# A change to a kernel

A Trainium2 kernel in Tile. Each change is traced through the code before it is run; then its result is given, and at the end why.

## The inputs

From the reference program:

~~~python
kernel_name = 'mk_gnn_preln_d1_gnn_r8_1a2732'
def setup_inputs(seed: int=0):
    np.random.seed(seed)
    _w = jnp.asarray
    def _rec_inputs():
        import jax
        import jax.numpy as jnp
        _gk = jax.random.key(seed)
        x = -0.0001394 + 0.9999 * jax.random.normal(jax.random.fold_in(_gk, 1), (6250, 768), jnp.float32)
        src = jax.random.randint(jax.random.fold_in(_gk, 2), (100000,), 0, 6250, jnp.int32)
        dst = jax.random.randint(jax.random.fold_in(_gk, 3), (100000,), 0, 6250, jnp.int32)
        _o = jnp.argsort(dst, stable=True)
        src = src[_o]
        dst = dst[_o]
        return (x, src, dst)
    x, src, dst = _rec_inputs()
    def _L0_gnn_setup():
        import jax, jax.numpy as jnp
        import numpy as np
        N = 6250
        E = 200000
        IN_DIM = 768
        HID = 256
        OUT_DIM = 768
        HEADS = 4
        NEG_SLOPE = 0.2
        def gat_conv(x, src, dst, W, a_src, a_dst, bias, heads):
            n = x.shape[0]
            h = (x @ W).reshape(n, heads, -1)
            alpha_s = (h * a_src[None]).sum(-1)
            alpha_d = (h * a_dst[None]).sum(-1)
            e = jax.nn.leaky_relu(alpha_s[src] + alpha_d[dst], NEG_SLOPE)
            m = jax.ops.segment_max(e, dst, num_segments=n)
            e = jnp.exp(e - m[dst])
            denom = jax.ops.segment_sum(e, dst, num_segments=n)
            alpha = e / (denom[dst] + 1e-16)
            out = jax.ops.segment_sum(h[src] * alpha[:, :, None], dst, num_segments=n)
            return out.reshape(n, -1) + bias
        key = jax.random.key(seed)
        ks = jax.random.split(key, 12)
        C1 = HID // HEADS
        x = jax.random.normal(ks[0], (N, IN_DIM), dtype=jnp.float32)
        edge_index = jax.random.randint(ks[1], (2, E), 0, N, dtype=jnp.int64)
        sc = lambda f: 1.0 / np.sqrt(f)
        W1 = jax.random.normal(ks[2], (IN_DIM, HEADS * C1), jnp.float32) * sc(IN_DIM)
        a_src1 = jax.random.normal(ks[3], (HEADS, C1), jnp.float32) * sc(C1)
        a_dst1 = jax.random.normal(ks[4], (HEADS, C1), jnp.float32) * sc(C1)
        b1 = jnp.zeros((HEADS * C1,), jnp.float32)
        W2 = jax.random.normal(ks[5], (HID, HID), jnp.float32) * sc(HID)
        a_src2 = jax.random.normal(ks[6], (1, HID), jnp.float32) * sc(HID)
        a_dst2 = jax.random.normal(ks[7], (1, HID), jnp.float32) * sc(HID)
        b2 = jnp.zeros((HID,), jnp.float32)
        Wm1 = jax.random.normal(ks[8], (HID, HID), jnp.float32) * sc(HID)
        bm1 = jnp.zeros((HID,), jnp.float32)
        Wm2 = jax.random.normal(ks[9], (HID, OUT_DIM), jnp.float32) * sc(HID)
        bm2 = jnp.zeros((OUT_DIM,), jnp.float32)
        return {'x': x, 'edge_index': edge_index, 'W1': W1, 'a_src1': a_src1, 'a_dst1': a_dst1, 'b1': b1, 'W2': W2, 'a_src2': a_src2, 'a_dst2': a_dst2, 'b2': b2, 'Wm1': Wm1, 'bm1': bm1, 'Wm2': Wm2, 'bm2': bm2}
    _L0_gnn_all = _L0_gnn_setup()
    _L0_gnn_in = {k: v for k, v in _L0_gnn_all.items() if k in ('W1', 'a_src1', 'a_dst1', 'b1', 'W2', 'a_src2', 'a_dst2', 'b2', 'Wm1', 'bm1', 'Wm2', 'bm2')}
    del _L0_gnn_all
    return {'x': x, 'src': src, 'dst': dst, 'L0_gnn_W1': _L0_gnn_in['W1'], 'L0_gnn_a_src1': _L0_gnn_in['a_src1'], 'L0_gnn_a_dst1': _L0_gnn_in['a_dst1'], 'L0_gnn_b1': _L0_gnn_in['b1'], 'L0_gnn_W2': _L0_gnn_in['W2'], 'L0_gnn_a_src2': _L0_gnn_in['a_src2'], 'L0_gnn_a_dst2': _L0_gnn_in['a_dst2'], 'L0_gnn_b2': _L0_gnn_in['b2'], 'L0_gnn_Wm1': _L0_gnn_in['Wm1'], 'L0_gnn_bm1': _L0_gnn_in['bm1'], 'L0_gnn_Wm2': _L0_gnn_in['Wm2'], 'L0_gnn_bm2': _L0_gnn_in['bm2']}
~~~

## The kernel

This version passes the check below. Parts that the changes do not touch are left out, as marked.

~~~python
from contextlib import ExitStack
from types import SimpleNamespace
import concourse.bass as bass
import concourse.tile as tile
from concourse import mybir
from concourse.bass import ds
from concourse.masks import make_identity
from concourse._compat import with_exitstack
F32 = mybir.dt.float32
BF16 = mybir.dt.bfloat16
I32 = mybir.dt.int32
AF = mybir.ActivationFunctionType
ALU = mybir.AluOpType
AX = mybir.AxisListType
P = 128
# ... lines 16 to 23 left out
NT = -(-N // P)
NQ = 4 * NT
TPG = 4
NG = NQ
# ... lines 28 to 36 left out
TPC = 8
# ... lines 38 to 42 left out
SOON_AT = {2 * g + 1: i for i, g in enumerate(SOON_GROUP)}
# ... lines 44 to 49 left out
NEXT_AT = {2 * g + 1: i for i, g in enumerate(NEXT_GROUP)}
# ... lines 51 to 53 left out
STEPS_AT = {t: [8 * t + 19 + k for k in (1, 2, 5, 8, 11, 14)] for t in range(NT - 2)}
# ... lines 55 to 79 left out
):
# ... lines 81 to 83 left out
    def pool(name, bufs, **kw):
        return ctx.enter_context(tc.tile_pool(name=name, bufs=bufs, **kw))
# ... lines 86 to 88 left out
    ps = edges_stack.enter_context(tc.tile_pool(name="ps", bufs=2, space=bass.MemoryType.PSUM))
# ... lines 90 to 92 left out
    ident = const.tile([P, P], F32, name="ident")
    make_identity(nc, ident)
# ... lines 95 to 109 left out
    both_ps = ps.tile([P, 4 * P], F32, name="iota_ps", bufs=1)
# ... lines 111 to 138 left out
    for layer, H in heads.items():
        table[layer] = dram.tile([NT * P, TW[layer]], F32, name=f"table{layer}")
        sd[layer] = const.tile([P, NT, 2 * H], F32, name=f"sd{layer}")
    def with_scores(ps, wp, W, WT, A, K, H, name):
# ... lines 143 to 145 left out
        scores_in(ps, w, *loaded, K, H)
# ... lines 147 to 153 left out
    def scores_in(ps, w, wt, a, K, H, tag="e", bufs=None):
        nc.vector.tensor_copy(w[:, :, HID:], scores(ps, wt, a, K, H, tag, bufs))
    def scores(ps, wt, a, K, H, tag, bufs):
        p = ps.tile([P, K, 2 * H], F32, name="aps", tag=tag, **({"bufs": bufs} if bufs else {}))
# ... lines 158 to 162 left out
    def in_parts(eng, parts, f, a, b):
        eng.tensor_copy(parts[0], f)
        eng.tensor_sub(a, f, parts[0])
        eng.tensor_copy(parts[1], a)
        eng.tensor_sub(b, a, parts[1])
        eng.tensor_copy(parts[2], b)
# ... lines 169 to 183 left out
    def edge_places(ones):
        dst_i = ones.tile([P, NET], I32, name="dst_i")
        dri = ones.tile([NCH, CH], I32, name="dri")
        for to, of in ((src_i, src_cols), (dst_i, dst_cols), (dri, dst_rows)):
            nc.sync.dma_start(to, of)
            for _ in range(4):
# ... lines 190 to 199 left out
        for _ in range(13):
            yield
        drm = ones.tile([NCH, CH], BF16, name="drm")
        nc.scalar.activation(dst_f, dst_i, AF.Copy)
        yield
        for d, to in ((dst_i, dcol), (dri, drm)):
            nc.vector.tensor_scalar(d, d, PAD_DST | P - 1, None, ALU.bitwise_and)
            yield
            nc.scalar.activation(to, d, AF.Copy)
# ... lines 209 to 218 left out
    gp = edges_stack.enter_context(tc.tile_pool(name="gathered", bufs=AHEAD + 2))
# ... lines 220 to 226 left out
        return gp.tile([P, TPG, max(TW.values())], F32, name="G")[:, :, :TW[layer]]
    def pair_in(layer):
        if half_free[layer]:
            return half_free[layer].pop()
        G = rows_in(layer)
# ... lines 232 to 243 left out
    def soon_places(k):
# ... lines 245 to 247 left out
        of = src_i[:, first:first + step * n].rearrange("p (n s) -> p n s", s=step)[:, :, :2]
        ok = soon_ok[:, k, :n]
        nc.vector.tensor_tensor(ok, of, soon_end[:, k, :n].unsqueeze(2).to_broadcast([P, n, 2]), ALU.is_lt)
        nc.vector.tensor_tensor(soon_i[:, k, :n], of, ok, ALU.mult)
# ... lines 252 to 259 left out
    def soon_away(held):
        for i in list(soon_G)[:max(len(soon_G) - held, 0)]:
            nc.sync.dma_start(soon_d[i], soon_G.pop(i).rearrange("p t c -> p (t c)"))
# ... lines 263 to 277 left out
    def present(pool, ok):
        d = pool.tile([P, P], F32, name="present", bufs=2)
        nc.scalar.activation(d, ident, AF.Copy, scale=ok)
        return d
    def soon_missing(pool, G, k):
        if 0 <= k < 2 * len(SOON):
            i, t = divmod(k, 2)
            there, hit = SOON[i], soon_hit.pop(k)
            assert not any(T in renewed for T in range(there, NT))
            d = present(pool, soon_ok[:, i % 2, i // 2, t:t + 1])
            soon_p[k] = ps.tile([P, TW[1]], F32, name="missing1", tag="n")
# ... lines 289 to 291 left out
    def soon_whole(G, k):
        if 0 <= k < 2 * len(SOON):
            i, t = divmod(k, 2)
            nc.scalar.activation(G[soon_pair[i] // 2][:, 2 + t], soon_p.pop(k), AF.Copy)
# ... lines 296 to 300 left out
    def next_places(i):
        of = src_i[:, 2 * next_pair[i]:2 * next_pair[i] + 2]
        nc.vector.tensor_scalar(next_ok[:, i], of, float(NEXT[i] * P), None, ALU.is_lt)
        nc.vector.tensor_tensor(next_i[:, i], of, next_ok[:, i], ALU.mult)
# ... lines 305 to 311 left out
    def next_away():
        for i in range(len(NEXT)):
            nc.sync.dma_start(next_d[i], next_G.pop(i))
# ... lines 315 to 326 left out
    def next_missing(pool, G, i, t):
        there, hit = NEXT[i], next_hit.pop((i, t))
        d = present(pool, next_ok[:, i, t:t + 1])
        next_p[i, t] = ps.tile([P, TW[2]], F32, name="missing2", tag="n")
# ... lines 331 to 334 left out
    def next_whole(G, i, t):
        nc.scalar.activation(G[next_pair[i] // 2][:, 2 + t], next_p.pop((i, t)), AF.Copy)
    def next_steps(g, pool, G):
        for i, at in enumerate(NEXT_GROUP):
            if g == at - 10:
                next_sources(pool, i)
            for t in range(2):
                first = at - 6 + 4 * t
# ... lines 343 to 349 left out
    with tc.tile_pool(name="w1p", bufs=1) as wp, tc.tile_pool(name="x1", bufs=6) as xp, \
            tc.tile_pool(name="wk1", bufs=3) as wk, tc.tile_pool(name="once", bufs=1) as ones:
        xs, xTs, means, cents, rs = {}, {}, {}, {}, {}
        def fetch_x(i):
            xs[i], _ = load_x(xp, i)
# ... lines 355 to 359 left out
        def moments(i):
            xt = xs[i] if i in TURNED else xs.pop(i)
# ... lines 362 to 371 left out
        def spread_means(i):
            mv, rstd = means[i]
            if i in TURNED:
                c = wk.tile([P, KI, P], F32, name="cent", bufs=2)
                nc.vector.tensor_scalar(c.rearrange("p k n -> p (k n)"), xs.pop(i), mv[:, 0:1], 0.0,
                                        ALU.subtract, ALU.max)
                half = KI // 2
                turned = [ps.tile([P, half, P], F32, name="x_ps", tag=tag, bufs=1)
                          for tag in ("factors", "parts")]
                for k in range(KI):
                    nc.tensor.transpose(turned[k // half][:, k % half], c[:, k], ident)
                means[i] = turned, rstd
                return
            m_ps = ps.tile([P, P], F32, name="mean_ps", tag="n")
            nc.tensor.transpose(m_ps, mv[:, 0:1].to_broadcast([P, P]), ident)
            means[i] = m_ps, rstd
        def centre(i):
            m_ps, rstd = means.pop(i)
            if i in TURNED:
                r = wk.tile([P, KI, P], F32, name="r", bufs=2)
                for k, half in enumerate(m_ps):
                    n = half.shape[1]
                    nc.scalar.activation(r[:, k * n:k * n + n], half, AF.Copy)
# ... lines 395 to 397 left out
            nc.vector.tensor_sub(c, xTs.pop(i), m_ps.unsqueeze(1).to_broadcast([P, KI, P]))
# ... lines 399 to 401 left out
        def features1(i):
            r, rstd = rs.pop(i)
            h_ps = ps.tile([P, HID + 8], F32, name="h_ps", tag="o", bufs=3)
# ... lines 405 to 410 left out
        def keep1(i, h_ps, rstd):
            row = kept[i]
            nc.scalar.activation(heads_row(row)[:, :, :HID // 4],
                                 h_ps[:, :HID].rearrange("p (h c) -> p h c", h=4), AF.Copy, scale=rstd)
            if i >= BARE:
                nc.scalar.activation(sd[1][:, i], h_ps[:, HID:], AF.Copy, scale=rstd)
                powers(row[:, RW[1]:RW[1] + 4], row[:, RW[1] + 4:], sd[1][:, i, :4])
        def halve(of, a1b):
            ha = wk.tile([P, 8, HID // 4], F32, name="ha", bufs=2)
            nc.gpsimd.tensor_tensor(ha.rearrange("p (k h) c -> p k h c", k=2),
                                    of.unsqueeze(1).to_broadcast([P, 2, 4, HID // 4]), a1b, ALU.mult)
            for n in (HID // 8, HID // 16):
                hb = wk.tile([P, 8, n], F32, name=f"ha{n}", bufs=2 if n > 16 else 6)
                nc.gpsimd.tensor_tensor(hb, ha[:, :, :n], ha[:, :, n:], ALU.add)
                ha = hb
            return ha
        def scores1(i):
            nc.vector.tensor_reduce(sd[1][:, i], halves.pop(i), AX.X, ALU.add)
# ... lines 429 to 434 left out
        warm_ps = ps.tile([P, 4 * P], F32, name="warm_ps", tag="o", bufs=3)
        def warm(n):
            for _ in range(n):
# ... lines 438 to 450 left out
        def spread_a1():
            p = ps.tile([P, 4 * P], F32, name="a1_ps", tag="o", bufs=3)
            for k in range(4):
                nc.tensor.transpose(p[:, k * P:(k + 1) * P], a1c[:, k:k + 1].to_broadcast([P, P]), ident)
# ... lines 455 to 461 left out
        for i in range(NT):
            h = features1(i)
            if i == 0:
                a1_ps = spread_a1()
                centre(1)
                nc.scalar.activation(a1b.rearrange("p k h c -> p (k h c)"), a1_ps, AF.Copy)
# ... lines 468 to 490 left out
            if 3 <= i < 3 + KI // 2:
                for k in range(2 * i - 6, 2 * i - 4):
                    nc.vector.tensor_reduce(w1[:, k, HID:], score_w[k], AX.X, ALU.add)
            if BARE <= i < 2 * BARE:
                scores1(i - BARE)
            keep1(i, *h)
            if 4 <= i < BARE + 4:
                halves[i - 4] = halve(heads_row(kept[i - 4])[:, :, :HID // 4], a1b)
            if BARE < i <= 2 * BARE:
                store1(i - BARE - 1)
            if BARE < i <= SOON_FROM - 3:
                store1(i - 1)
            if i >= SOON_FROM - 3:
                store1(i)
                soon_rows(i + 1)
                soon_away(SOON_HELD)
            if i >= 4:
                next(pieces, None)
    def prepare(wk, layer, H):
        win = wk.tile([P, NG + 4, 3 * H if layer == 1 else 1], BF16 if layer == 1 else F32, name="win")
        own = wk.tile([P, NT, H], F32, name="own")
        with tc.tile_pool(name=f"prep{layer}", bufs=1) as tmp:
            return prepared(tmp, layer, H, win, own)
    def prepared(wk, layer, H, win, own):
        s, d = sd[layer][:, :, :H], sd[layer][:, :, H:]
        rho = wk.tile([P, NT, H], F32, name="rho")
        nc.scalar.activation(rho, d, AF.Exp, scale=SLOPE - 1.0)
        if layer == 1:
            parts = wk.tile([P, NT, H, 3], BF16, name="parts")
            nc.vector.tensor_copy(parts[:, :, :, 0], rho)
            r1 = wk.tile([P, NT, H], F32, name="r1")
            nc.vector.tensor_sub(r1, rho, parts[:, :, :, 0])
            nc.vector.tensor_copy(parts[:, :, :, 1], r1)
            r2 = wk.tile([P, NT, H], F32, name="r2")
            nc.vector.tensor_sub(r2, r1, parts[:, :, :, 1])
            nc.vector.tensor_copy(parts[:, :, :, 2], r2)
            pv = parts.rearrange("p n h k -> p n (h k)").unsqueeze(2)
        else:
            pv = rho.unsqueeze(2)
        for q in range(4):
            r = slice(32 * q, 32 * q + 32)
            to = win[r, q:q + NG].rearrange("p (n j) k -> p n j k", j=4)
            of = pv[r].to_broadcast([32, NT, 4, win.shape[2]])
            if q % 2:
                nc.scalar.activation(to, of, AF.Copy)
            else:
                nc.vector.tensor_copy(to, of)
        nc.vector.memset(win[64:96, 0:2], 0.0)
        nc.vector.memset(win[96:128, 0:3], 0.0)
        nc.vector.memset(win[0:32, NG:NG + 4], 0.0)
        e1 = wk.tile([P, NT, H], F32, name="e1")
        nc.scalar.activation(e1, s, AF.Exp)
        e2 = wk.tile([P, NT, H], F32, name="e2")
        nc.scalar.activation(e2, s, AF.Exp, scale=SLOPE)
        v = wk.tile([P, NT, H], F32, name="v")
        nc.vector.tensor_mul(v, e2, rho)
        nc.vector.tensor_max(own, v, e1)
        nc.vector.tensor_reduce(flags[:, layer - 1:layer], sd[layer].rearrange("p n k -> p (n k)"),
                                AX.X, ALU.max, apply_absolute_value=True)
        return SimpleNamespace(win=win, own=own)
    drow, mask = {}, {}
    at_end = []
    def rest(n):
        k = 0
        while k < (1 if at_end else n):
            k += 1
            yield 1
    def fetch_rows(r):
        if r < NET // 16:
            drow[r] = rowsp.tile([P, 16 * P], BF16, name="drow")
            nc.sync.dma_start(drow[r], bcast(dmod_d, 16 * P, r * 16 * P))
    def layer_edges(layer, H, node, pre, matched, pre_pool):
        C = HID // H
        with tc.tile_pool(name=f"eg{layer}", bufs=6) as eg, \
                tc.tile_pool(name=f"hw{layer}", bufs=4 if layer == 1 else 11) as hwp, \
                tc.tile_pool(name=f"sum{layer}", bufs=4) as sums, \
                tc.tile_pool(name=f"sm{layer}", bufs=4) as sm:
            G, hot, e_ps, o_ps = {}, {}, {}, {}
            parts = {}
            if layer == 1:
                bank = ps.tile([P, 4 * P], F32, name="factors", tag="factors", bufs=1)
                factors, rest_ps = bank[:, :2 * 16 * 3 * H], bank[:, 2 * 16 * 3 * H:]
                factors = factors.rearrange("p (s t k) -> p s t k", s=2, t=16)
                node.keep_own(pre.own, rest_ps)
            else:
                u_ps = mine_ps[:, :2 * P].rearrange("p (t n) -> p t n", t=2)
                rho_ps = [ps.tile([P, 2, P], F32, name="rho_ps", tag=tag, bufs=1)
                          for tag in ("factors", "parts")]
            def tiles(g):
                return range(max(TPG * g, FIRST) - TPG * g, min(TPG * g + TPG, LAST) - TPG * g)
            def gather(g):
                if not 0 <= g < NG:
                    return
                at, back = (SOON_AT, soon_back) if layer == 1 else (NEXT_AT, next_back)
                G[g] = rows_in(layer)
                for t in tiles(g):
                    k = TPG * g + t
                    if k // 2 in at:
                        if t % 2 == 0:
                            back(at[k // 2], G[g][:, t:t + 2])
                        continue
                    n = min(P, LEAD + E - k * P)
                    if n < P:
                        nc.vector.memset(G[g][:, t], 0.0)
                    nc.gpsimd.indirect_dma_start(
                        out=G[g][:n, t], out_offset=None, in_=table[layer],
                        in_offset=bass.IndirectOffsetOnAxis(ap=src_i[:n, k:k + 1], axis=0))
            def both(u):
                return tiles(2 * u)[0], TPG + tiles(2 * u + 1)[-1] + 1
            def make_mask(u):
                if layer == 2 or not 0 <= u < NU:
                    return
                a, b = (t * P for t in both(u))
                mask[u] = maskp.tile([P, 8 * P], BF16, name="mask")
                at = u % 2 * 8 * P
                nc.scalar.activation(mask[u][:, a:b], drow[u // 2][:, at + a:at + b], AF.Abs,
                                     bias=less_p)
                nc.scalar.activation(mask[u][:, a:b], mask[u][:, a:b], AF.Relu, bias=ones_c, scale=-1.0)
            def make_hot(g):
                if not 0 <= g < NG:
                    return
                T = tiles(g)
                k, n = TPG * g + T[0], len(T)
                hot[g] = (eg if layer == 1 else hwp).tile([P, TPG, P], F32, name="hot")
                nc.vector.tensor_tensor(
                    hot[g][:, T[0]:T[0] + n], iota_ps.unsqueeze(1).to_broadcast([P, n, P]),
                    dcol[:, k:k + n].unsqueeze(2).to_broadcast([P, n, P]), ALU.is_equal)
            def ranges(t):
                for u in (2 * t, 2 * t + 1):
                    a, b = both(u)
                    yield u, u % 2 * 8, a, b
            def meet(t):
                if t >= NT:
                    return
                if layer == 2:
                    for u in (2 * t, 2 * t + 1):
# ... lines 627 to 654 stand in the diff
                    return
                n, u = of.stop - of.start, g // 2
                Gg = G[g][:, of]
                if layer == 1:
                    e1, e2 = Gg[:, :, RW[1]:RW[1] + 4], Gg[:, :, RW[1] + 4:]
                    at = TPG * (g % 4) + first
                    rho, v, w = (e_ps[g // 4][:, at:at + n, k * H:(k + 1) * H] for k in range(3))
                    nc.vector.tensor_mul(v, e2, rho)
                    nc.vector.tensor_max(w, v, e1)
                    hw = hwp.tile([P, TPG, H, C + 1], F32, name="hw")
                    nc.vector.tensor_mul(
                        hw[:, of], Gg[:, :, :RW[1]].rearrange("p t (h c) -> p t h c", h=H),
                        w.unsqueeze(3).to_broadcast([P, n, H, C + 1]))
                else:
                    row, e1, e2 = rho_ps[u // 2 % 2][:, u % 2], Gg[:, :, HID:HID + 1], Gg[:, :, HID + 2:]
                    if one_by_one:
                        for k in range(of.start, of.stop):
                            nc.vector.tensor_scalar(u_ps[:, k % 2], row, e2[:, k - first],
                                                    e1[:, k - first], ALU.mult, ALU.max)
                            nc.vector.tensor_mul(hot[g][:, k], hot[g][:, k], u_ps[:, k % 2])
                    else:
                        for k in range(of.start, of.stop, 2):
                            m = min(2, of.stop - k)
                            a, b = e1[:, k - first:k - first + m], e2[:, k - first:k - first + m]
                            nc.vector.tensor_mul(u_ps[:, :m], row.unsqueeze(1).to_broadcast([P, m, P]),
                                                 b.to_broadcast([P, m, P]))
                            nc.vector.tensor_max(u_ps[:, :m], u_ps[:, :m], a.to_broadcast([P, m, P]))
                            nc.vector.tensor_mul(hot[g][:, k:k + m], hot[g][:, k:k + m], u_ps[:, :m])
                if u not in o_ps:
                    o_ps[u] = ps.tile([P, RW[layer]], F32, name="o_ps", tag="o", bufs=3)
                for k in range(of.start, of.stop):
                    r = (hw[:, k].rearrange("p h c -> p (h c)") if layer == 1 else
                         Gg[:, k - first, :RW[2]])
                    nc.tensor.matmul(o_ps[u], hot[g][:, k], r, start=(g % 2 == 0 and k == 0),
                                     stop=(g % 2 == 1 and k == tiles(g)[-1]))
            def pair(g, p):
                if g >= NG - 3:
                    group(g, 2 * p, 2, g == NG - 1)
                elif p == 1:
                    group(g, 0, TPG)
            done, run, late, begun = {}, {}, [], {}
            def take_sum(u):
                acc = sums.tile([P, RW[layer]], F32, name="acc")
                if u == 0:
                    nc.vector.tensor_copy(acc, o_ps.pop(u))
                else:
                    nc.vector.scalar_tensor_tensor(acc, run[0], keep[:, u % 2:u % 2 + 1],
                                                   o_ps.pop(u), ALU.mult, ALU.add)
                for Q in (2 * u - 1, 2 * u):
                    t, q = divmod(Q, 4)
                    if not 0 <= t < NT - 1:
                        continue
                    if q == 0:
                        done[t] = sums.tile([P, RW[layer]], F32, name="sum", bufs=3)
                    r = slice(32 * q, 32 * q + 32)
                    nc.scalar.activation(done[t][r], acc[r], AF.Copy)
                    if q == 3:
                        late.append(node.steps(t, done.pop(t)))
                        begun[late[-1]] = t
                run[0] = acc
                return acc
            def carry_over(acc):
                nc.vector.memset(acc[96:], 0.0)
                run[0] = node.whole(NT - 1, acc)
            def gather_up(u):
                if u == NU - 1:
                    late.append(node.steps(NT - 1, None, run[0], o_ps.pop(u)))
                    return
                acc = take_sum(u)
                if u == NU - 2:
                    carry_over(acc)
            def advance(g, half=0):
                if layer == 2:
                    for step in list(late):
                        at = STEPS_AT[begun[step]]
                        while at and at[0] <= 2 * g + half:
                            at.pop(0)
                            next(step, 0)
                        if not at:
                            late.remove(step)
                    return
                for _ in range(2 if NG - 4 <= g < NG - 2 else 1):
                    for step in list(late):
                        if next(step, 0) == 0:
                            late.remove(step)
            if layer == 1:
                fetch_rows(0)
                soon_away(0)
                for r in range(1, 3):
                    fetch_rows(r)
                soon_sources(pre_pool, 0)
                fetch_rows(3)
                for u in range(4):
                    make_mask(u)
            else:
                next_away()
            make_hot(0)
            for g in range(AHEAD):
# ... lines 753 to 764 stand in the diff
                g = h // 2
                if h % 2 == 0:
                    return None
                if g % 2 and 5 <= g < NG - 6:
                    return (g - 5) // 2
                return {NG - 6: NU - 5, NG - 5: NU - 4, NG - 3: NU - 3}.get(g)
            def last_pairs():
                idle_ps = ps.tile([P, 4 * P], F32, name="idle_ps", tag="o", bufs=3)
                def stay_warm(n):
                    for _ in range(n):
                        nc.tensor.matmul(idle_ps, idle[:, :P], idle, start=True, stop=True)
                acc = take_sum(NU - 2)
                before, = late
                stay_warm(8)
                pair(NG - 2, 0)
                next(before)
                carry_over(acc)
                next(before)
                stay_warm(2)
                next(before)
                pair(NG - 2, 1)
                next(before)
                pair(NG - 1, 0)
                pair(NG - 1, 1)
                next(before)
                last = node.steps(NT - 1, None, run[0], o_ps.pop(NU - 1))
                for of in (last, last, before, last, before, before, last):
                    next(of, 0)
                late.clear()
            hot_at, made = {}, 1
            for g in range(NG):
                lead = 1 + (max(0, min(6, (g - NG + 25) // 3)) if layer == 2 else g >= NG - 4)
                hot_at[g] = range(made, min(NG, g + 1 + lead))
                made = hot_at[g].stop
            for g in range(NG):
                t, j = divmod(g, 4)
                if layer == 2 and g >= NG - 2:
                    if g == NG - 2:
                        last_pairs()
                    continue
                if g == NG - 2:
                    at_end.append(g)
                while gathered < min(NG, g + 1 + min(AHEAD, max(4, SHORT - g), max(2, SHORT + 19 - g))):
                    gather(gathered)
                    gathered += 1
                pair(g, 0)
                if g == NG - 1:
                    pair(g, 1)
                if g == NG - 2:
                    gather_up(NU - 2)
                advance(g)
                if taken_up(2 * g) is not None:
                    gather_up(taken_up(2 * g))
                for h in hot_at.get(g, ()):
                    make_hot(h)
                if j == 0:
# ... lines 821 to 828 stand in the diff
                    make_mask((g + (11 if layer == 1 else 7)) // 2)
# ... lines 830 to 839 stand in the diff
                            if g == hits_at + 3 + (k % 2 == 0):
                                soon_whole(G, k)
                            if g == hits_at:
                                soon_hits(pre_pool, k)
                            if g == hits_at + 1 + (k % 2 == 0):
                                soon_missing(pre_pool, G, k)
                        if g == at - 13:
# ... lines 847 to 852 stand in the diff
                    pair(g, 1)
                if layer == 2 and j == 3:
# ... lines 855 to 863 stand in the diff
            if layer == 1:
                gather_up(NU - 1)
                advance(NG)
            while late:
                advance(NG)
            at_end.clear()
    def turn(o, p):
        for j in range(KH):
            nc.tensor.transpose(p[:, j], o[:, j * P:(j + 1) * P], ident)
    def straighten(wk, layer, p):
        rT = wk.tile([P, KH, P], F32, name="rT")
        for j in range(KH):
            nc.scalar.activation(rT[:, j], p[:, j], AF.Relu, bias=bT[layer][:, j:j + 1])
        return rT
    with tc.tile_pool(name="w2p", bufs=1) as wp, tc.tile_pool(name="wk2", bufs=2) as wk:
        soon_away(SOON_HELD // 2)
        w2 = wp.tile([P, KH, HID + 2], F32, name="w2")
        nc.sync.dma_start(w2[:, :, :HID], W2.rearrange("(k p) f -> p k f", p=P))
        w2_in = weights_in(wp, W2T, A2, KH, 1, "w2")
        class Node1:
            own = []
            def prefetch(self, t):
                pass
            def ahead(self, t):
                pass
            def keep_own(self, own, rest_ps):
                n = 0
                for to in (own_ps, rest_ps):
                    m = min(NT - n, to.shape[1] // 4)
                    to = to[:, :4 * m].rearrange("p (n h) -> p n h", h=4)
                    nc.vector.tensor_copy(to, own[:, n:n + m])
                    self.own.extend(to[:, k] for k in range(m))
                    n += m
                assert n == NT
            def whole(self, t, sum_):
                n = HID // 4 + 1
                mine = mine_ps.rearrange("p (h c) -> p h c", h=4)
                nc.vector.tensor_mul(mine, heads_row(kept[t]),
                                     self.own[t].unsqueeze(2).to_broadcast([P, 4, n]))
                all_ = wk.tile([P, 4, n], F32, name="all_")
                nc.vector.tensor_add(all_, mine, sum_.rearrange("p (h c) -> p h c", h=4))
                return all_
            def steps(self, t, sum_, most=None, last=None):
                C = HID // 4
                if most is None:
                    if not at_end:
                        yield from rest(10 if t < NT - 5 else 2)
                    all_ = self.whole(t, sum_)
                else:
                    all_ = wk.tile([P, 4, C + 1], F32, name="all_")
                    nc.vector.tensor_add(all_, most, last.rearrange("p (h c) -> p h c", h=4))
                rden = rden_ps[:, t % 2 * 4:t % 2 * 4 + 4]
                nc.vector.reciprocal(rden, all_[:, :, C])
                o = wk.tile([P, HID], F32, name="o")
                nc.vector.tensor_mul(o.rearrange("p (h c) -> p h c", h=4), all_[:, :, :C],
                                     rden.unsqueeze(2).to_broadcast([P, 4, C]))
                p = ps.tile([P, KH, P], F32, name="tp", tag="n")
                turn(o, p)
                yield from rest(4)
                rT = straighten(wk, 1, p)
                h_ps = ps.tile([P, HID + 2], F32, name="h_ps", tag="n")
                for k in range(KH):
                    nc.tensor.matmul(h_ps, rT[:, k], w2[:, k], start=(k == 0), stop=(k == KH - 1))
                yield from rest(4)
                renewed.add(t)
                row = kept[t][:, :TW[2]]
                nc.scalar.activation(row[:, :HID], h_ps[:, :HID], AF.Copy)
                powers(row[:, HID:HID + 1], row[:, HID + 2:], h_ps[:, HID:HID + 1])
                nc.vector.memset(row[:, HID + 1:HID + 2], 1.0)
                nc.sync.dma_start(table[2][t * P:(t + 1) * P], row)
                nc.scalar.activation(sd[2][:, t], h_ps[:, HID:], AF.Copy)
        with tc.tile_pool(name="pre1", bufs=1) as pre:
            pre1 = prepare(pre, 1, 4)
            layer_edges(1, 4, Node1(), pre1,
                        lambda: scores_in(ps, w2, *w2_in, KH, 1, "parts", 1), pre)
    with tc.tile_pool(name="wmp", bufs=1) as wp, tc.tile_pool(name="x3", bufs=4) as xp, \
            tc.tile_pool(name="wk3", bufs=2) as wk, tc.tile_pool(name="pre2", bufs=1) as pre:
        wm1 = wp.tile([P, KH, HID], F32, name="wm1")
        wm2 = wp.tile([P, KH, OUT_DIM], F32, name="wm2")
        bm1c = wp.tile([P, KH], F32, name="bm1c")
# ... lines 944 to 948 left out
        def matched():
            vars(pre2).update(vars(prepare(pre, 2, 1)))
# ... lines 951 to 956 left out
        def hold(ok):
# ... lines 958 to 960 left out
            nc.vector.tensor_reduce(flags[:, 2:3], rel, AX.X, ALU.min)
# ... lines 962 to 965 left out
            nc.vector.tensor_reduce(flags[:, 3:4], rel2, AX.X, ALU.max)
# ... lines 967 to 969 left out
            n_ps = ps.tile([1, 4], F32, name="n_ps", tag="n")
            nc.tensor.matmul(n_ps, ones_c, bad, start=True, stop=True)
            n_sb = ok.tile([1, 1], F32, name="n_sb")
            nc.vector.tensor_reduce(n_sb, n_ps, AX.X, ALU.add)
            nc.vector.tensor_scalar(bad_i, n_sb, 1.0, None, ALU.min)
        def start_y(s, y_ps=None, last=False):
            if y_ps is None and last:
                y_ps = ps.tile([P, half], F32, name="y_ps", tag="o", bufs=3)
            elif y_ps is None:
                y_ps = ps.tile([P, half], F32, name="y_ps", tag="n")
            nc.tensor.matmul(y_ps, ones_r, bm2r[:, s * half:(s + 1) * half], start=True, stop=False)
            return y_ps
        class Node2:
# ... lines 983 to 988 left out
            def prefetch(self, t):
                for i in (t - 1, t) if t == NT - 2 else (t - 1,) if 0 < t < NT - 2 else ():
                    self.fetch(i)
                if t == 3:
                    with tc.tile_pool(name="ok", bufs=1) as ok:
# ... lines 994 to 999 left out
            def whole(self, t, sum_):
                all_ = wk.tile([P, RW[2]], F32, name="all_")
                if t == NT - 1:
                    nc.vector.scalar_tensor_tensor(all_, kept[t][:, :RW[2]], pre2.own[:, t], sum_,
                                                   ALU.mult, ALU.add)
# ... lines 1005 to 1009 left out
            def steps(self, t, sum_, most=None, last=None):
# ... lines 1011 to 1020 left out
                nc.scalar.activation(o, all_[:, :HID], AF.Copy, scale=rden)
                p, m_ps = ps.tile([P, 2, KH, P], F32, name="tp", tag="n").rearrange("p s k n -> s p k n")
# ... lines 1023 to 1035 left out
                xt, n = self.xs.pop(t)
# ... lines 1037 to 1067 left out
        layer_edges(2, 1, Node2(), pre2, matched, pre)
# ... lines 1069 to 1071 left out
def general(ctx, tc, v):
    nc = tc.nc
    KH = HID // P
    const, dram, bcast, ident, sd, table = (
        v[k] for k in ("const", "dram", "bcast", "ident", "sd", "table"))
    NTP = NT + 1
    RWG = 4 * (HID // 4 + 1)
    with ExitStack() as own:
        def pool(name, bufs, **kw):
            return own.enter_context(tc.tile_pool(name=name, bufs=bufs, **kw))
        keepp = pool("gen", 1)
        sm = pool("gsm", 1)
        wk = pool("gwk", 1)
        ps = pool("gps", 2, space=bass.MemoryType.PSUM)
# ... lines 1086 to 1097 left out
        with tc.tile_pool(name="gonce", bufs=1) as ones:
# ... lines 1099 to 1103 left out
            nc.vector.tensor_reduce(ends[:NCH, 0:1], drf, AX.X, ALU.min)
# ... lines 1105 to 1108 left out
            nc.vector.tensor_reduce(ends[:NCH, 1:2], real, AX.X, ALU.max)
# ... lines 1110 to 1132 left out
        def chunk(layer, H, c, b):
            C = HID // H
            idx = sm.tile([P, TPC], I32, name="idx")
            nc.sync.dma_start(idx, v["src_cols"][:, ds(c * TPC, TPC)])
            di = sm.tile([P, TPC], I32, name="di")
            nc.sync.dma_start(di, v["dst_cols"][:, ds(c * TPC, TPC)])
            df = sm.tile([P, TPC], F32, name="df")
            nc.vector.tensor_copy(df, di)
            TWl = v["TW"][layer]
            G = wk.tile([P, TPC, TWl], F32, name="G", tag="G")
# ... lines 1143 to 1146 left out
            if layer == 1:
                sc = sm.tile([P, TPC, 4], F32, name="sc")
# ... lines 1149 to 1154 left out
            s_in = sm.tile([P, H, TPC], F32, name="s_in")
            nc.scalar.activation(s_in, sc.rearrange("p t h -> p h t"), AF.Copy)
            s_ps = ps.tile([P, P], F32, name="s_ps", tag="tp")
            nc.tensor.transpose(s_ps[:H * TPC], s_in.rearrange("p h t -> p (h t)"), ident)
            s_sb = sm.tile([H * TPC, P], F32, name="s_sb")
            nc.scalar.activation(s_sb, s_ps[:H * TPC], AF.Copy)
# ... lines 1161 to 1164 left out
            base = sm.tile([P, 1], F32, name="base")
            nc.vector.tensor_copy(base, first[:, ds(b, 1)])
            nid = sm.tile([P, 2], F32, name="nid")
            nc.vector.tensor_scalar(nid, pidx, base, None, ALU.add)
            drel = sm.tile([P, TPC], F32, name="drel")
# ... lines 1170 to 1178 left out
            top = sm.tile([P, 2, H], F32, name="top")
            junk = wk.tile([P, CH], F32, name="junk", tag="junk")
            for h in range(H):
                S = wk.tile([P, CH], F32, name="S", tag="S")
                nc.sync.dma_start(S, bcast(s_d, CH, h * CH))
                for w in range(2):
                    nc.vector.tensor_tensor_reduce(
                        out=junk, in0=pen[:, w], in1=S, scale=1.0, scalar=-BIG,
                        op0=ALU.add, op1=ALU.max, accum_out=top[:, w, h:h + 1])
            was = sm.tile([P, 2, 2, H], F32, name="was")
            nc.vector.tensor_copy(was, st[:, ds(b, 2), :, :H])
            new = sm.tile([P, 2, H], F32, name="new")
            nc.vector.tensor_max(new, was[:, :, 0], top)
            both = sm.tile([P, 2, 2, H], F32, name="both")
            nc.vector.tensor_add(both[:, :, 0], was[:, :, 0], was[:, :, 1])
            nc.vector.tensor_add(both[:, :, 1], new, was[:, :, 1])
            m = sm.tile([P, 2, 3, H], F32, name="m")
# ... lines 1196 to 1200 left out
            fall = sm.tile([P, 2, H], F32, name="fall")
            nc.vector.tensor_sub(fall, m[:, :, 0], m[:, :, 1])
            fade = sm.tile([P, 2, H], F32, name="fade")
            nc.scalar.activation(fade, fall, AF.Exp)
            e_ps = ps.tile([P, TPC, 2, H], F32, name="e_ps", tag="mm")
            for t in range(TPC):
                for w in range(2):
                    nc.tensor.matmul(e_ps[:, t], mask[:, w, t * P:(t + 1) * P], m[:, w, 1:3],
                                     start=(w == 0), stop=(w == 1))
            z = sm.tile([P, TPC, H], F32, name="z")
            nc.vector.tensor_add(z, sc, e_ps[:, :, 1])
            l = sm.tile([P, TPC, H], F32, name="l")
            nc.vector.scalar_tensor_tensor(l, z, SLOPE, z, ALU.mult, ALU.max)
            d = sm.tile([P, TPC, H], F32, name="d")
            nc.vector.tensor_sub(d, l, e_ps[:, :, 0])
            dn = sm.tile([P, TPC, H], F32, name="dn")
            nc.vector.tensor_scalar(dn, d, 0.0, None, ALU.min)
            wt = sm.tile([P, TPC, H], F32, name="wt")
# ... lines 1219 to 1224 left out
            nc.scalar.activation(hw[:, :, :, C], wt, AF.Copy)
# ... lines 1226 to 1231 left out
            for w in range(2):
                o_ps = ps.tile([P, RWG], F32, name="o_ps", tag="o")
# ... lines 1234 to 1245 left out
        def turned(layer, H, i):
            C = HID // H
            av = acc[:, ds(i, 1), :H * (C + 1)].rearrange("p t (h c) -> p (t h) c", h=H)
            den = sm.tile([P, H], F32, name="den")
            nc.vector.tensor_scalar(den, av[:, :, C], 1e-16, None, ALU.add)
            rden = sm.tile([P, H], F32, name="rden")
# ... lines 1252 to 1255 left out
            p = ps.tile([P, KH, P], F32, name="tp", tag="tp")
            for j in range(KH):
                nc.tensor.transpose(p[:, j], o[:, j * P:(j + 1) * P], ident)
# ... lines 1259 to 1264 left out
        w2 = v["with_scores"](ps, keepp, v["W2"], v["W2T"], v["A2"], KH, 1, "gw2")
        with tc.For_i(0, NT) as i:
            rT = turned(1, 4, i)
            h_ps = ps.tile([P, HID + 2], F32, name="h_ps", tag="mm")
# ... lines 1269 to 1271 left out
            nc.scalar.activation(row[:, :HID + 1], h_ps[:, :HID + 1], AF.Copy)
            nc.vector.memset(row[:, HID + 1:], 1.0)
            nc.sync.dma_start(table[2][ds(i * P, P)], row)
            nc.scalar.activation(sd[2][:, ds(i, 1)], h_ps[:, HID:].unsqueeze(1), AF.Copy)
# ... lines 1276 to 1287 left out
        def finish(i, first, n):
# ... lines 1289 to 1292 left out
            m_ps = ps.tile([P, KH, P], F32, name="m_ps", tag="mm")
# ... lines 1294 to 1301 left out
            for s in range(2):
                y_ps = ps.tile([P, half], F32, name="y_ps", tag="e")
# ... lines 1304 to 1310 left out
        finish(NT - 1, slice((NT - 1) * P, N), N - (NT - 1) * P)
# ... lines 1312 to 1320 left out
        H, C = vectors[0].shape
# ... lines 1322 to 1351 left out
~~~

## The check

Each version is built for the chip and then run in the instruction-level simulator with its race detector on. The run must end, and the outputs must be finite and agree with the reference within bounds. A version can fail by a data race, a semaphore race, a deadlock, NaN or inf, wrong values, a read of memory that it has not written, or a refusal by the build. The simulator fills memory that was never written with NaN and refuses most reads of bytes that still belong to an earlier tile. Tile gives a tile its slot at its first write; tiles of one tag take their slots in the order in which the code first writes them, while other ready work may be reordered; a deadlock over slots is found when the kernel is built.

## Change 1, to the kernel above

~~~diff
--- before.py
+++ after.py
@@ -627,28 +627,32 @@
                         nc.tensor.transpose(rho_ps[t % 2][:, u % 2],
                                             pre.win[:, 2 * u + 2].to_broadcast([P, P]), ident)
                     return
-                parts[t] = ps.tile([P, 16, 3 * H], F32, name="e_parts", tag="parts", bufs=1)
                 for u, at, a, b in ranges(t):
                     m = mask.pop(u)
-                    for k in range(a, b):
-                        nc.tensor.matmul(parts[t][:, at + k], m[:, k * P:(k + 1) * P],
-                                         pre.win[:, 2 * u + 2], start=True, stop=True)
-            def met(t):
-                (_, _, a, _), (_, at, _, b) = ranges(t)
-                return slice(a, at + b)
+                    for k in range(a, b, 4):
+                        q, n = (at + k) // 4, (min(k + 4, b) - k) * P
+                        nc.tensor.matmul(lanes[32 * q:32 * q + 3 * H, :n], pre.win[:, 2 * u + 2],
+                                         m[:, k * P:k * P + n], start=True, stop=True,
+                                         tile_position=(0, 32 * q))
             def parts_out(t):
                 if t >= NT:
                     return
-                to = sm.tile([P, 16, 3 * H], F32, name="parts_sb", bufs=3)
-                nc.scalar.activation(to[:, met(t)], parts[t][:, met(t)], AF.Copy)
-                parts[t] = to
+                parts[t] = sm.tile([P, 4 * P], F32, name="lanes_sb", bufs=2)
+                nc.scalar.activation(parts[t], lanes, AF.Copy)
+            def spread(t):
+                if t < NT:
+                    of = parts.pop(t)
+                    for c in range(4):
+                        nc.tensor.transpose(lanes[:, c * P:(c + 1) * P], of[:, c * P:(c + 1) * P], ident)
             def join(t):
                 if layer == 2 or t >= NT:
                     return
                 e_ps[t] = factors[:, t % 2]
-                nc.vector.tensor_reduce(
-                    e_ps[t][:, met(t), :H],
-                    parts.pop(t)[:, met(t)].rearrange("p t (h k) -> p t h k", k=3), AX.X, ALU.add)
+                of = lanes.rearrange("p (c j r) -> p j c r", c=4, j=4)
+                for h in range(H):
+                    nc.vector.tensor_reduce(
+                        e_ps[t].rearrange("p (j c) k -> p j c k", c=4)[:, :, :, h],
+                        of[:, :, :, 3 * h:3 * h + 3], AX.X, ALU.add)
             def group(g, first, n, one_by_one=False):
                 of = slice(first, min(first + n, tiles(g)[-1] + 1))
                 if of.start >= of.stop:
@@ -753,12 +757,17 @@
                 gather(g)
             gathered = AHEAD
             matched()
-            meet(0)
             if layer == 2:
+                meet(0)
                 meet(1)
-            if layer == 1:
-                parts_out(0)
-            join(0)
+            else:
+                lanes = ps.tile([P, 4 * P], F32, name="lanes", tag="parts", bufs=1)
+                nc.vector.memset(lanes, 0.0)
+                for t in range(2):
+                    meet(t)
+                    parts_out(t)
+                    spread(t)
+                    join(t)
             def taken_up(h):
                 if layer == 2:
                     return UP_AT.get(h)
@@ -821,8 +830,8 @@
                     if layer == 1:
                         fetch_rows(t + 4)
                     node.prefetch(t)
-                    if layer == 1:
-                        meet(t + 2 if t > 0 else 1)
+                    if layer == 1 and t > 0:
+                        meet(t + 2)
                 elif j == (2 if t < NT - 1 else 1):
                     node.ahead(t)
                 elif j % 2 and (layer == 2 or t > 0):
@@ -830,10 +839,9 @@
                 if layer == 1 and t == 0:
                     for u in ((), (4, 5), (6,), (7,))[j]:
                         make_mask(u)
-                    if j == 1:
-                        parts_out(1)
                     if j == 2:
                         meet(2)
+                        parts_out(2)
                 if layer == 1:
                     for i, at in enumerate(SOON_GROUP):
                         for k, hits_at in ((2 * i, at - (8 if at <= SHORT else 6)), (2 * i + 1, at - (5 if at <= SHORT else 4))):
@@ -847,6 +855,10 @@
                             soon_sources(pre_pool, i)
                 else:
                     next_steps(g, pre_pool, G)
+                if layer == 1 and j == 1 and t > 0:
+                    parts_out(t + 2)
+                if layer == 1 and j == (2 if t > 0 else 3):
+                    spread(t + 2)
                 if layer == 1 and 100 <= g < 100 + len(NEXT):
                     next_places(g - 100)
                 if g < NG - 1:
@@ -855,9 +867,7 @@
                     meet(t + 2)
                 advance(g, 1)
                 if j == 3:
-                    if layer == 1:
-                        parts_out(t + 2)
-                    join(t + 1)
+                    join(t + 2)
                 if taken_up(2 * g + 1) is not None:
                     gather_up(taken_up(2 * g + 1))
                 hot.pop(g, None)
~~~

### Trace

1. The diff, hunk by hunk.
- Hunk 1: layer-1 `meet` swaps operands. `pre.win[:, 2u+2]` (bf16, [128,12]) becomes stationary, up to 512 mask columns move, and the output is `lanes[32q:32q+12, :n]`. `parts_out` copies all of `lanes` to SBUF `lanes_sb` (pool `sm`, bufs=2, 2 KiB each). New `spread` transposes four 128-column blocks back into `lanes`. `join` becomes four `tensor_reduce` from `lanes` into `factors[:, t%2]`.
- Hunk 2: `lanes` is one PSUM tile [128,512] fp32, tag "parts", bufs=1, zeroed by VectorE. The prologue runs all four stages for t=0,1.
- Hunk 3: `meet(t+2)` at j=0 only for t>0.
- Hunk 4: `parts_out(1)` removed, `parts_out(2)` added after `meet(2)`.
- Hunk 5: `parts_out(t+2)` at j=1, `spread(t+2)` at j=2 (j=3 for t=0).
- Hunk 6: `join(t+2)` replaces `parts_out(t+2)` and `join(t+1)` at j=3.

2. Are the new operands legal? H=4, so each matmul writes 12 partitions from 32q, at most 512 fp32 columns, which is one bank. `tile_position=(0, 32 * q)` matches the output's start partition, as the Trainium skill's "TensorE: Matmul & The Clock Gate" requires, with positions 0, 32, 64 and 96 allowed. All four are column tiles of row tile 0. Both operands are bf16. The transposes are fp32 in and out. The reduce has one PSUM input with free dims [4,4,3] and a 4-byte output. These lines give the build nothing to refuse.

3. Do the indices land correctly? For a full t: u=2t has at=0, k=0,4, so q=0,1. u=2t+1 has at=8, so q=2,3. After `meet`, `lanes[32q+r, c*128+e]` holds part r of edge e of tile 4q+c. Transposing block c gives `lanes[e, c*128+32q+r]`. The view `"p (c j r) -> p j c r"` has j=q, and the output `"p (j c) k"` puts it at tile 4j+c, column h. The source columns `3h:3h+3` match `parts` laid out as `(h k)`. The mapping needs a to be a multiple of 4. `g % 2 == 0 and k == 0` as the start flag shows even groups start at 0, except possibly g=0, where `FIRST` decides. The value of `FIRST` is left out.

4. Is `lanes` written before the whole-tile read? `nc.vector.memset(lanes, 0.0)` covers all bytes before the first `meet`. Rows 12..31 of each quadrant later hold the previous transposes' finite values. They land in r≥12, which `join` never reads. Each matmul has `start=True` and overwrites its own columns. At the last tile NT=49, and t=48 has NU-1=97 as its second u. A short range leaves stale finite columns, which go to tiles outside `tiles(g)`, and `group` does not read those. No unwritten read arises here.

5. Does tag "parts" deadlock or overflow? `matched()` runs `scores_in(..., "parts", 1)` before `lanes` is first written, and its reader `tensor_copy(w[:, :, HID:], ...)` waits on nothing from `lanes`. `lanes` is 2048 bytes, one bank, so the tag does not grow. Its last reader is `join(48)` at t=46, j=3. Layer 2's `rho_ps` on "parts" is written after that. `lanes_sb` alternates written and read, so two slots suffice. The SBUF change is 4096 bytes against 3×768=2304, which is small.

6. Are masks ready, and is the stage order on `lanes` sound? The prologue makes masks 0..3 before `meet(0)` and `meet(1)`. At t=0 masks 4 and 5 come at j=1 and `meet(2)` follows at j=2. Masks 6 and 7 precede `meet(3)` at g=4. At g=5, `make_mask(8)`, and at g=7 `make_mask(9)`, precede `meet(4)` at g=8. Per t>0 the order is meet j=0, `parts_out` j=1, `spread` j=2, `join` j=3, next meet. Tile tracks these accesses of one tile and serializes two engines in one bank. This place closes.

7. Do two slots of `factors` hold the new lead? `factors.rearrange("p (s t k) -> p s t k", s=2, t=16)` has two slots, and `e_ps[t] = factors[:, t % 2]`. Before the change, `join(t+1)` at j=3 wrote the slot opposite to t. Now `join(t+2)` writes slot t%2, the slot of t itself. The readers are `group`'s `rho, v, w = e_ps[g // 4][:, at:at+n, ...]` with at=4·(g%4)+first. For t=0, j=3 (g=3): `pair(3,0)` does nothing since g<193. `pair(g, 1)` under `if g < NG - 1` comes next, then `advance(g, 1)`, then `join(2)`. So all readers of slot 0 for t=0 are written before the overwrite, and all are VectorE instructions on one tile with tracked dependencies. Groups 4..7 read slot 1, filled by `join(1)` in the prologue. Middle trip t=20: g=83 reads slot 0 tiles 12..15, then `join(22)` refills it, and g=84 reads slot 1 from `join(21)` at g=79. At the end, `join(48)` runs at g=187 after `pair(187,1)`. Groups 188..191 read slot 1, and `join(49)` returns early. Groups 192..195 read slot 0. `e_ps[g // 4]` keys stay defined. The reuse is closed by the position of `pair(g, 1)` above `join(t + 2)`.

8. Does `join` disturb neighbours in that bank? It writes columns k=0..3 of each 12-wide record, all 16 tiles, within 384 floats. `v` and `w` sit at k=4..11, and `rest_ps` starts at column 384. Neither is touched. `w` is consumed by `tensor_mul(hw...)` within the same `group`.

9. Layer 2. `join(t+2)` returns at `layer == 2`. `meet(0)` and `meet(1)` keep their order, and `lanes` is not referenced on that path. `parts_out` and `spread` are called only under `layer == 1`. `lanes` is bound in `layer_edges` before the first layer-1 `meet`, so the closures resolve it.

10. Numerics. Each real edge's mask column is one-hot over destination rows, so the matmul selects three bf16 parts exactly in fp32. The copy and fp32 transpose carry them, and the three-term sum is as before. The transposes' writes follow the matmuls on TensorE, separated by the ScalarE copy they depend on. The Trainium skill's "PSUM — Partial Sum Buffer" allows different column tiles to share a bank.

11. Weighing. No printed line leads to a failure. The riskiest new access is `join(t + 2)` overwriting `factors[:, t % 2]`, closed by `pair(g, 1)` standing before it at j=3. Next is the whole-tile read `activation(parts[t], lanes, AF.Copy)`, closed by `nc.vector.memset(lanes, 0.0)`. The remaining risk is `FIRST` not being a multiple of 4, which would shift columns for group 0, and the small SBUF growth. The version is expected to pass.

Verdict before the run: it passes the check (chance of passing: 66 in 100).

### Result

The version passed the check. It also gave the right result on a Trainium2 chip.

## Why change 1 passed

A near version deadlocked:

~~~text
DeadlockException: Deadlock detected!
Tile aps_2370 (needed by I-2371, InstMatmult from kernel.py::160) is waiting for a slot of tag 'parts' of pool 'ps' (bufs=1); all of that tag's slots are held by lanes_2232.
Tile G_2459 (needed by I-2462, InstDMACopy from kernel.py::597) is waiting for a slot of tag 'G' (without tag= or offset=, a tile's tag is its name) of pool 'gathered' (bufs=10); all of that tag's slots are held by G_2266, G_2279, G_2292, G_2305, G_2318, G_2331, G_2344, G_2357, G_2404, G_2430.
If the tiles on a line above must be live at the same time, raise bufs= for their tag or give some of them another tag.
  line 1358, in kernel: with tile.TileContext(nc) as tc:
~~~

From that version to this one:

~~~diff
--- before.py
+++ after.py
@@ -573,6 +573,4 @@
                 factors = factors.rearrange("p (s t k) -> p s t k", s=2, t=16)
                 node.keep_own(pre.own, rest_ps)
-                lanes = ps.tile([P, 4 * P], F32, name="lanes", tag="parts", bufs=1)
-                nc.vector.memset(lanes, 0.0)
             else:
                 u_ps = mine_ps[:, :2 * P].rearrange("p (t n) -> p t n", t=2)
@@ -764,4 +762,6 @@
                 meet(1)
             else:
+                lanes = ps.tile([P, 4 * P], F32, name="lanes", tag="parts", bufs=1)
+                nc.vector.memset(lanes, 0.0)
                 for t in range(2):
                     meet(t)
~~~

The tightest place is PSUM tag "parts", which has `bufs=1`. `lanes` holds that one slot from its first write until `join(48)`, so any other "parts" tile of layer 1 must be written and read before it. `matched()` runs `scores_in(ps, w2, *w2_in, KH, 1, "parts", 1)`, which makes `aps` on that tag. Tile gives a slot at the first write, and tiles of one tag are first written in code order. In this version `nc.vector.memset(lanes, 0.0)` stands below `matched()`, so `aps` takes the slot, is freed by `tensor_copy(w[:, :, HID:], ...)`, and only then does `lanes` take it.

The near version put the tile and its memset at the top of `layer_edges`, above `matched()`. The message names that pair: `aps_2370` waits for tag 'parts', held by `lanes_2232`. The cycle follows from the code: under `tc.manual_schedule()` TensorE issues in the written order, so the matmuls of `meet(0)` stand behind the `aps` matmuls, which wait for the slot of `lanes`; `lanes` is released only after its last reader, `join(48)`, and not even `join(0)` can run before `meet(0)`. The wait of `G_2459` on 'gathered' is likely a consequence of that stall. The build found the deadlock, so no program was made.

The second tight place is `join(t + 2)` refilling `factors[:, t % 2]`. It stands below `pair(g, 1)` at j=3, so every read of tile t precedes it.

The trace in hindsight. Step 5 decided it: it set `matched()` and its "parts" tile before the first write of `lanes`, the order the near version broke. Step 11 then ranked the `factors` refill and the whole-tile read above it and did not name this slot order among the risks. Step 3 rested on the left-out `FIRST`, and steps 4, 5 and 7 on NT=49 and NU=98 inferred from left-out constants. The pass, with the right result on the chip, settles for these inputs the doubts on column alignment for group 0 and on SBUF growth.

To carry over. When a change adds a long-lived tile on an existing `bufs=1` tag, list every other tile of that tag, including those made inside callbacks such as `matched()`, and check that each is written and fully read before the new tile's first write, a memset included, or is first written only after the new tile's last read, as layer 2's `rho_ps` is.
